# A change to a kernel

A Trainium2 kernel in raw Bass. Each change is traced through the code before it is run; then its result is given, and at the end why.

## The inputs

From the reference program:

~~~python
kernel_name = 'mk_gnn_resnorm_d1_gnn_r8_8547be'
_drawn_inputs = setup_inputs
def setup_inputs(seed: int=0):
    np.random.seed(seed)
    _w = jnp.asarray
    def _rec_inputs():
        import jax
        import jax.numpy as jnp
        _gk = jax.random.key(seed)
        x = -0.0001006 + 1 * jax.random.normal(jax.random.fold_in(_gk, 1), (12500, 96), jnp.float32)
        _s = jax.random.randint(jax.random.fold_in(_gk, 2), (200000,), 0, 12500, jnp.int32)
        _d = jax.random.randint(jax.random.fold_in(_gk, 3), (200000,), 0, 12500, jnp.int32)
        _loop = jnp.arange(12500, dtype=jnp.int32)
        src = jnp.concatenate([_s, _d, _loop])
        dst = jnp.concatenate([_d, _s, _loop])
        _o = jnp.argsort(dst, stable=True)
        src = src[_o]
        dst = dst[_o]
        edge_attr_96 = 5.93493e-05 + 1.00006 * jax.random.normal(jax.random.fold_in(_gk, 11), (412500, 96), jnp.float32)
        return (x, src, dst, edge_attr_96)
    x, src, dst, edge_attr_96 = _rec_inputs()
    def _L0_gnn_setup():
        import jax, jax.numpy as jnp
        import numpy as np
        N_NODES = 6250
        N_EDGES = 100000
        IN_DIM = 96
        NUM_HEADS = 8
        HEAD_DIM = IN_DIM // NUM_HEADS
        key = jax.random.key(seed)
        ks = jax.random.split(key, 11)
        s = 1.0 / np.sqrt(IN_DIM)
        return {'x': jax.random.normal(ks[0], (N_NODES, IN_DIM), dtype=jnp.float32), 'edge_index': jax.random.randint(ks[1], (2, N_EDGES), 0, N_NODES, dtype=jnp.int64), 'edge_attr': jax.random.normal(ks[2], (N_EDGES, IN_DIM), dtype=jnp.float32), 'Wq': jax.random.normal(ks[3], (IN_DIM, IN_DIM), dtype=jnp.float32) * s, 'bq': jax.random.normal(ks[4], (IN_DIM,), dtype=jnp.float32) * s, 'Wk': jax.random.normal(ks[5], (IN_DIM, IN_DIM), dtype=jnp.float32) * s, 'bk': jax.random.normal(ks[6], (IN_DIM,), dtype=jnp.float32) * s, 'We': jax.random.normal(ks[7], (IN_DIM, IN_DIM), dtype=jnp.float32) * s, 'be': jax.random.normal(ks[8], (IN_DIM,), dtype=jnp.float32) * s, 'Wv': jax.random.normal(ks[9], (IN_DIM, IN_DIM), dtype=jnp.float32) * s, 'bv': jax.random.normal(ks[10], (IN_DIM,), dtype=jnp.float32) * s}
    _L0_gnn_all = _L0_gnn_setup()
    _L0_gnn_in = {k: v for k, v in _L0_gnn_all.items() if k in ('Wq', 'bq', 'Wk', 'bk', 'We', 'be', 'Wv', 'bv')}
    del _L0_gnn_all
    return {'x': x, 'src': src, 'dst': dst, 'edge_attr_96': edge_attr_96, 'L0_gnn_Wq': _L0_gnn_in['Wq'], 'L0_gnn_bq': _L0_gnn_in['bq'], 'L0_gnn_Wk': _L0_gnn_in['Wk'], 'L0_gnn_bk': _L0_gnn_in['bk'], 'L0_gnn_We': _L0_gnn_in['We'], 'L0_gnn_be': _L0_gnn_in['be'], 'L0_gnn_Wv': _L0_gnn_in['Wv'], 'L0_gnn_bv': _L0_gnn_in['bv']}
def setup_inputs(seed=0):
    import zlib
    import numpy as np
    out = dict(_drawn_inputs(seed))
    spreads = {}
    factors = {}
    for name, (base, spread) in spreads.items():
        noise = np.random.default_rng([zlib.crc32(name.encode()), seed]).standard_normal(out[name].shape)
        drawn = base * np.exp(spread * noise) if base else spread * noise
        out[name] = jnp.asarray(drawn.astype(out[name].dtype))
    for name, factor in factors.items():
        out[name] = (out[name] * factor).astype(out[name].dtype)
    return out
~~~

## The kernel

This version passes the check below. Parts that the changes do not touch are left out, as marked.

~~~python
from contextlib import ExitStack
import concourse.bass as bass
from concourse import mybir
ALU = mybir.AluOpType
ACT = mybir.ActivationFunctionType
AX_X = mybir.AxisListType.X
F32 = mybir.dt.float32
BF16 = mybir.dt.bfloat16
I32 = mybir.dt.int32
I16 = mybir.dt.int16
P = 128
HEADS = 8
G = 4
CHUNK = P * G
WIN = 32
WIN_SHIFT = 5
PARTS = 3
SUM_LAG = 5
DEPTH = 4
MSG_RING = 8
OUT_RING = 8
TURN_DST = 9
SQ = 32
SEL = WIN * PARTS
SEL_READ = 106
SEL_LOAD = 102
RING = 8
HALF = RING // 2
EA_RING = 16
EA_GROUP = 4
EA_AHEAD = 16
IDX_RING = 16
IDX_GROUP = 4
IDX_AHEAD = 8
NP = 125
NP16 = 112
BATCH = 4
NOWHERE = -1.0e6
def at_least(engine, sem, value):
    if not (isinstance(value, int) and value <= 0):
        engine.wait_ge(sem, value)
def run_steps(engine, step, chunks, lag, round_values=None, lead=0, unroll=RING, ahead=0):
    rounds = (chunks - 1 - ahead) // unroll
    for s in range(-lead, unroll):
        step(s, s % unroll, None)
    with engine.Fori(1, rounds) as i:
        values = [None] * unroll if round_values is None else round_values(i)
        for u in range(unroll):
            step(i * unroll + u, u, values[u])
    for s in range(rounds * unroll, chunks + lag):
        step(s, s % unroll, None)
def run_batches(engine, step, batches, lag, shift=0, unroll=4):
    rounds = (batches - 1 - shift) // unroll
    for b in range(unroll + shift):
        step(b, b % unroll)
    with engine.Fori(1, rounds) as i:
        for u in range(unroll):
            step(i * unroll + u + shift, (u + shift) % unroll)
    for b in range(rounds * unroll + shift, batches + lag):
        step(b, b % unroll)
def gnn_kernel(nc, x, src, dst, edge_attr, Wq, bq, Wk, bk, We, be, Wv, bv, out):
    N, D = x.shape
    E = src.shape[0]
    HD = D // HEADS
    DA = D + 1
    DZ = D + HEADS
    C = (E + CHUNK - 1) // CHUNK
    FULL = E // CHUNK
    DUP = C * CHUNK - E
    NQ = 115
    NJ = FULL // NQ
    TILES = N // NP
    N_PAD = (N + WIN + P - 1) // P * P
    QSCALE = float(HD) ** -0.5
    EPS_LN = 1e-5
    assert NQ * NJ == FULL and FULL == C - 1 and NP * TILES == N
    BATCHES = TILES // BATCH
    assert TILES % BATCH == 0 and BATCHES % 4 == 1 and 1 << WIN_SHIFT == WIN
    assert N_PAD < 1 << 15 and SEL <= P
    assert G * D + WIN <= 512 and D % SQ == 0 and P % SQ == 0 and BATCH * max(DZ, NP) <= 512 and NQ * G <= 512 and BATCH % 2 == 0
    kv_dram = nc.dram_tensor("kv_table", (N, 2 * D), F32)
    q_dram = nc.dram_tensor("q_table", (N_PAD * PARTS, D), BF16)
    dst16_dram = nc.dram_tensor("dst_by_chunk", (C * CHUNK,), I16)
    base_dram = nc.dram_tensor("chunk_base", (C,), I32)
    extra_dram = nc.dram_tensor("chunk_extra_windows", (C,), I32)
    with ExitStack() as ctx:
        def sb(name, shape, dt=F32):
            return ctx.enter_context(nc.sbuf_tensor(name, shape, dt))
        def sem(name):
            return ctx.enter_context(nc.semaphore(name))
        iota_i = sb("iota_i", [P, P], I32)
        part_i = sb("part_i", [P, 1], I32)
        iota = sb("iota", [P, P])
# ... lines 94 to 104 left out
        ea = ea_mem[0:D, :].rearrange("p (c e) -> p c e", e=CHUNK)
# ... lines 106 to 109 left out
        msg_mem = sb("msg_mem", [P, MSG_RING * G * DZ])
        msg = msg_mem[:, :].rearrange("p (c g f) -> p c g f", g=G, f=DZ)
# ... lines 112 to 131 left out
        rel = sb("rel", [P, C * G])
# ... lines 133 to 136 left out
        eaT = sb("eaT", [DA, DEPTH, CHUNK])
        away = sb("away", [SEL, 2, CHUNK], BF16)
        ohT = sb("ohT", [SEL, MSG_RING, CHUNK], BF16)
        oh = sb("oh", [P, DEPTH, G, WIN])
        kqe = sb("kqe", [P, G, D])
        raw_score = sb("raw_score", [P, G * HEADS])
        score = sb("score", [P, 2, G * HEADS])
# ... lines 144 to 147 left out
        x_res = spare[:, 0:4 * BATCH * D].rearrange("p (u j d) -> p u j d", j=BATCH, d=D)
        y = kv_mem[:, 0:OUT_RING * BATCH * D].rearrange("p (u j d) -> p u j d", j=BATCH, d=D)
        z_inv = sb("z_inv", [P, 2, BATCH, HEADS])
        y_stats = sb("y_stats", [P, 2, BATCH, 6])
        mean_var = sb("mean_var", [P, 2, BATCH, 2])
        eps = sb("eps", [P, 1])
        std = sb("std", [P, 2, BATCH])
        std_inv = sb("std_inv", [P, 2, BATCH])
        shift = sb("shift", [P, 2, BATCH])
        bank = [ctx.enter_context(nc.psum_tensor(f"bank{i}", [P, 512], F32)) for i in range(8)]
        e_ps = [bank[i][:, 0:G * D] for i in range(DEPTH)]
        sum_ps = [bank[i][0:DZ, G * D:G * D + WIN] for i in range(DEPTH)]
        q_ps = bank[DEPTH:2 * DEPTH]
        iota_made = sem("iota_made")
        ident_step = sem("ident_step")
        ident_ready = sem("ident_ready")
        ones_ready = sem("ones_ready")
        zero_set = sem("zero_set")
        w_kvq_in = sem("w_kvq_in")
        w_e_in = sem("w_e_in")
        dst_in = sem("dst_in")
        src_in = sem("src_in")
        src_end_in = sem("src_end_in")
        src_float = sem("src_float")
        src_turned = sem("src_turned")
# ... lines 173 to 209 left out
        pe_step = sem("pe_step")
        ea_turned = sem("ea_turned")
# ... lines 212 to 217 left out
        exp_done = sem("exp_done")
        msg_ready = sem("msg_ready")
# ... lines 220 to 261 left out
        NODE_PARTS = [(0, NP16), (NP16, NP)]
        def landed_half(engine, c, u):
            if isinstance(c, int):
                engine.wait_ge(dst_b_in[u // HALF], 16 * (c // RING + 1))
            else:
                engine.wait_ge(dst_b_in[u // HALF], (c - u) * (16 // RING) + 16)
        def landed(engine, sems, c, u, per_load):
            if isinstance(c, int):
                engine.wait_ge(sems[u], per_load * (c // RING + 1))
            else:
                engine.wait_ge(sems[u], (c - u) * (per_load // RING) + per_load)
        IN_TAB = "these tables hold a chunk's least destination and how many further windows it has"
        def load_bases(engine, first):
            return nc.values_load_multi_w_load_instructions(
                base_tab[0:1, bass.ds(first, RING)], engines=(engine.engine,), min_val=0, max_val=N - 1,
                skip_runtime_bounds_check_because=IN_TAB)[1]
        def taken(engine, sem, value=1):
            engine.wait_ge(sem, value)
            engine.sem_clear(sem)
        f_looked = sem("f_looked")
        def further_pass(engine, chunk, every=None):
            reach = engine.value_load(most[0:1, 0:1], min_val=0, max_val=N // WIN)
            with engine.If(reach > 0):
                with engine.Fori(0, C) as c:
                    if every is not None:
                        every(c)
                    extra = engine.value_load(extra_tab[0:1, bass.ds(c, 1)], min_val=0, max_val=N // WIN)
                    with engine.If(extra > 0):
                        chunk(c, extra)
                    engine.sem_inc(f_looked, 1)
        def wait_all(engine, sems):
            for u in range(4):
                engine.wait_ge(sems[u], 32 * ((BATCHES - u + 3) // 4))
        def wait_batch(engine, sems, b, u):
            ring = len(sems)
            engine.wait_ge(sems[u], 32 * (b // ring + 1) if isinstance(b, int) else (b - u) * (32 // ring) + 32)
        def within(node):
            return nc.s_assert_within(node, 0, N - 1, skip_runtime_bounds_check_because=
                                      "a chunk's windows end with the one that holds its greatest destination")
        def load_edges(engine, s, g):
            count = min(EA_GROUP, C - s) if isinstance(s, int) else EA_GROUP
            whole = count - 1 if isinstance(s, int) and s + count == C else count
            parts = [(s * CHUNK, g * EA_GROUP, whole)] + ([(E - CHUNK, g * EA_GROUP + whole, 1)] if whole < count else [])
            for edge, slot, chunks in parts:
                for k in range(0, D, SQ):
                    engine.dma_start(ea[k:k + SQ, slot:slot + chunks, :].rearrange("i c (b f) -> i (c b) f", f=SQ),
                                     edge_attr[bass.ds(edge, chunks * CHUNK), k:k + SQ].rearrange(
                                         "(b i) f -> i b f", i=SQ)).then_inc(ea_in[g], 16)
        def landed_edges(engine, c, u):
            if isinstance(c, int):
                last = c // EA_GROUP == (C - 1) // EA_GROUP
                engine.wait_ge(ea_in[u // EA_GROUP], 16 * (D // SQ) * (c // EA_RING + (2 if last else 1)))
            else:
                engine.wait_ge(ea_in[u // EA_GROUP], (c - u) * (16 * (D // SQ) // EA_RING) + 16 * (D // SQ))
        def load_destinations(engine, s, h):
            count = min(HALF, C - s) if isinstance(s, int) else HALF
            engine.dma_start(dst_b[:, h * HALF:h * HALF + count, :], dst16_dram[bass.ds(s * CHUNK, count * CHUNK)].rearrange(
                "(a c r) -> a c r", a=1, c=count).to_broadcast((SEL_LOAD, count, CHUNK))).then_inc(dst_b_in[h], 16)
        def load_x(engine, b, h):
            for lo, hi in NODE_PARTS:
                engine.dma_start(x_in[lo:hi, h, :, :], x_t[lo:hi, bass.ds(b * BATCH, BATCH), :]).then_inc(x_in_landed[h], 16)
# ... lines 323 to 325 left out
            def node_batch(b, u):
                if not isinstance(b, int) or 4 <= b < BATCHES:
                    sp.wait_ge(x_turned, b - 3)
                    load_x(sp, b, u)
                if not isinstance(b, int) or b >= 3:
                    m, um = b - 3, (u - 3) % 4
                    sp.wait_ge(kv_evac_act, m + 1)
                    sp.wait_ge(kv_evac_dve, m + 1)
                    for lo, hi in NODE_PARTS:
                        sp.dma_start(kv_t[lo:hi, bass.ds(m * BATCH, BATCH), :], kv_out[lo:hi, um, :, :]).then_inc(kv_stored[um], 16)
# ... lines 336 to 342 left out
            def load_queries(u, base):
                sp.dma_start(q_win[:, u, :], q_dram[bass.ds(base * PARTS, SEL_READ), :]).then_inc(q_win_in[u], 16)
            def half_round(s, h, bases):
                sp.wait_ge(pe_step, s - HALF)
                sp.sem_inc(loads_allowed, 1)
                for k in range(min(HALF, C - s) if isinstance(s, int) else HALF):
                    base = sp.value_load(base_tab[0:1, bass.ds(s + k, 1)], min_val=0, max_val=N - 1) if bases is None else bases[k]
                    load_queries(h * HALF + k, base)
# ... lines 351 to 356 left out
            def store_queries(b, u):
                sp.wait_ge(q_parts_ready, b + 1)
                for lo, hi in NODE_PARTS:
                    sp.dma_start(q_t[lo:hi, bass.ds(b * BATCH, BATCH), :, :], q_out[lo:hi, u, :, :, :]).then_inc(q_stored[u], 16)
# ... lines 361 to 377 left out
            def first_edge_of(c):
                return nc.s_assert_within(c * CHUNK - (c // (C - 1)) * DUP, 0, E - CHUNK,
                                          skip_runtime_bounds_check_because="c is below C")
            def further(c, extra):
                base = sp.value_load(base_tab[0:1, bass.ds(c, 1)], min_val=0, max_val=N - 1)
                first_edge = first_edge_of(c)
                for k in range(0, D, SQ):
                    sp.dma_start(ea[k:k + SQ, 0, :].rearrange("i (b f) -> i b f", f=SQ),
                                 edge_attr[bass.ds(first_edge, CHUNK), k:k + SQ].rearrange("(b i) f -> i b f", i=SQ)).then_inc(f_ea_in, 16)
                sp.dma_start(dst_b[0:SEL, 0, :], dst16_dram[bass.ds(c * CHUNK, CHUNK)].rearrange(
                    "(a r) -> a r", a=1).to_broadcast((SEL, CHUNK))).then_inc(f_dst_in, 16)
                sp.dma_start(q_win[0:SEL, 0, :], q_dram[bass.ds(base * PARTS, SEL), :]).then_inc(f_q_win_in, 16)
                with sp.Fori(0, extra) as j:
                    taken(sp, f_load_go)
                    row = within(base + (j + 1) * WIN)
                    sp.dma_start(q_win[0:SEL, 0, :], q_dram[bass.ds(row * PARTS, SEL), :]).then_inc(f_q_win_in, 16)
                taken(sp, f_chunk_done)
            def load_res(b, u):
                for lo, hi in NODE_PARTS:
                    sp.dma_start(x_res[lo:hi, u, :, :], x_t[lo:hi, bass.ds(b * BATCH, BATCH), :]).then_inc(x_res_in[u], 16)
# ... lines 398 to 402 left out
            def output(b, u):
                if not isinstance(b, int) or 1 <= b and b + 3 < BATCHES:
                    sp.wait_ge(res_added, b)
                    load_res(b + 3, (u + 3) % 4)
                if not isinstance(b, int) or b >= 2:
                    v = (u - 2) % OUT_RING
                    sp.wait_ge(y_ready, b - 1)
                    for lo, hi in NODE_PARTS:
                        sp.dma_start(out_t[lo:hi, bass.ds((b - 2) * BATCH, BATCH), :], y[lo:hi, v, :, :]).then_inc(y_stored[v], 16)
# ... lines 412 to 415 left out
        def _(pool):
# ... lines 417 to 456 left out
            pool.dma_start(base_dram[0:FULL].rearrange("(q j) -> q j", j=NJ), lohi_i[0:NQ, 0, :]).then_inc(range_stored, 16)
            pool.dma_start(extra_dram[0:FULL].rearrange("(q j) -> q j", j=NJ), lohi_i[0:NQ, 3, :]).then_inc(range_stored, 16)
            pool.dma_start(base_dram[FULL:C].rearrange("(a r) -> a r", a=1), lohi_end_i[:, 0:1]).then_inc(range_stored, 16)
            pool.dma_start(extra_dram[FULL:C].rearrange("(a r) -> a r", a=1), lohi_end_i[:, 3:4]).then_inc(range_stored, 16)
            pool.wait_ge(range_stored, 64)
            pool.dma_start(base_tab[:, :], base_dram.rearrange("(a c) -> a c", a=1)).then_inc(tabs_in, 16)
            pool.dma_start(extra_tab[:, :], extra_dram.rearrange("(a c) -> a c", a=1)).then_inc(tabs_in, 16)
            pool.dma_start(base_all[:, :], base_dram.rearrange("(a c) -> a c", a=1).to_broadcast((P, C))).then_inc(tabs_in, 16)
            wait_all(pool, kv_stored)
            def step(s, u, _):
                slot = u % RING
                at_least(pool, msg_ready, s - RING + 1)
                if u % IDX_GROUP == 0:
                    pool.wait_ge(src_copied, s + IDX_GROUP if not isinstance(s, int) else min(s + IDX_GROUP, C))
                pool.sem_inc(slots_taken, 1)
                for g in range(G):
                    pool.indirect_dma_start(kv[:, slot, g, :], None, kv_dram[:, :],
                                            bass.IndirectOffsetOnAxis(ap=src_idx[:, u, g:g + 1], axis=0)
                                            ).then_inc(kv_in[slot], 16)
            run_steps(pool, step, C, 0, unroll=IDX_RING)
            def gather(c):
                taken(pool, f_src_in)
                for g in range(G):
                    pool.indirect_dma_start(kv[:, 0, g, :], None, kv_dram[:, :],
                                            bass.IndirectOffsetOnAxis(ap=src_idx[:, 0, g:g + 1], axis=0)
                                            ).then_inc(f_kv_in, 16)
            def further(c, extra):
                pool.sem_inc(f_looked, 1)
            pool.wait_ge(most_ready, 1)
            further_pass(pool, further, gather)
            def finish(b, u):
                if not isinstance(b, int) or b < BATCHES:
                    pool.wait_ge(y_attended, b + 1)
                    wait_batch(pool, x_res_in, b, u % 4)
                    nc.gpsimd.tensor_tensor(y[0:NP, u, :, :], y[0:NP, u, :, :], x_res[0:NP, u % 4, :, :], ALU.add).then_inc(res_added, 1)
                if not isinstance(b, int) or b >= 2:
                    w = u % 2
                    pool.wait_ge(std_inverted, b - 1)
                    nc.gpsimd.tensor_tensor(shift[0:NP, w, :], zero[0:NP, 0:1].to_broadcast((NP, BATCH)), mean_var[0:NP, w, :, 0],
                                            ALU.subtract).then_inc(mean_negated, 1)
                    pool.wait_ge(mean_negated, b - 1)
                    nc.gpsimd.tensor_tensor(shift[0:NP, w, :], shift[0:NP, w, :], std_inv[0:NP, w, :], ALU.mult).then_inc(coef_ready, 1)
            run_batches(pool, finish, BATCHES, 2, 0, OUT_RING)
        @block.tensor
        def _(pe):
# ... lines 502 to 527 left out
            def turn(j, nat, ps, turned):
                for g in range(G):
                    last = nc.tensor.transpose(ps[:, g * NQ:(g + 1) * NQ],
                                               nat[:, j * CHUNK + g * P:j * CHUNK + (g + 1) * P], ident[0:NQ, 0:NQ])
                last.then_inc(turned, 1)
# ... lines 533 to 543 left out
            def query_batch(b, u):
                at_least(pe, q_first_off, b - 3)
                for j in range(BATCH):
                    last = nc.tensor.matmul(bank[2 + u][0:NP, j * D:(j + 1) * D], xT[:, (b * BATCH + j) * NP:(b * BATCH + j + 1) * NP],
                                            w_kvq[:, 2 * D:3 * D], start=True, stop=True)
                last.then_inc(q_done, 1)
# ... lines 550 to 559 left out
            def step(s, u, _):
                n, v, w = s - SUM_LAG, u % DEPTH, (u - SUM_LAG) % MSG_RING
                projecting = not isinstance(s, int) or s < C
                summing = not isinstance(s, int) or n >= 0
                if projecting:
                    pe.wait_ge(ea_turned, s + 1)
                    for g in range(G):
                        if g == 1:
                            pe.wait_ge(ohT_built, s + 1)
                        nc.tensor.matmul(e_ps[v][:, g * D:(g + 1) * D], eaT[:, v, g * P:(g + 1) * P],
                                         w_e[:, :], start=True, stop=True)
                    landed(pe, q_win_in, s, u, 16)
                    for g in range(G):
                        last = nc.tensor.matmul(q_ps[v][:, g * D:(g + 1) * D], ohT[:, u, g * P:(g + 1) * P], q_win[0:SEL, u, :],
                                                start=(g == 0), stop=(g == G - 1), skip_group_check=True)
                else:
                    pe.wait_ge(msg_ready, n + 1)
                if summing:
                    for g in range(G):
                        last = nc.tensor.matmul(sum_ps[v], msg[:, w, g, :], oh[:, w % DEPTH, g, :],
                                                start=(g == 0), stop=(g == G - 1), skip_group_check=True)
                last.then_inc(pe_step, 1)
            run_steps(pe, step, C, SUM_LAG)
            def further(c, extra):
                def add_queries(first):
                    taken(pe, f_ohT_built)
                    taken(pe, f_q_win_in, 16)
                    for g in range(G):
                        last = nc.tensor.matmul(q_ps[0][:, g * D:(g + 1) * D], away[:, 0, g * P:(g + 1) * P], q_win[0:SEL, 0, :],
                                                start=first and g == 0, stop=(g == G - 1), skip_group_check=True)
                    last.then_inc(f_q_added, 1)
                taken(pe, f_turned)
                for g in range(G):
                    last = nc.tensor.matmul(e_ps[0][:, g * D:(g + 1) * D], eaT[:, 0, g * P:(g + 1) * P], w_e[:, :],
                                            start=True, stop=True)
                last.then_inc(f_e_ready, 1)
                add_queries(True)
                with pe.Fori(0, extra) as j:
                    add_queries(False)
                taken(pe, f_msg_ready)
                with pe.Fori(0, extra) as j:
                    taken(pe, f_oh_built)
                    for g in range(G):
                        last = nc.tensor.matmul(sum_ps[1], msg[:, 0, g, :], oh[:, 0, g, :],
                                                start=(g == 0), stop=(g == G - 1))
                    last.then_inc(f_sums_ready, 1)
                    taken(pe, f_acc_added)
                pe.sem_inc(f_chunk_done, 1)
                pe.sem_inc(f_chunk_done_act, 1)
# ... lines 609 to 612 left out
            def turn_back(b, u):
                h = u % 2
                at_least(pe, y_attended, b - 1)
                for j in range(BATCH):
                    last = nc.tensor.transpose(bank[h][0:NP, j * DZ:(j + 1) * DZ], acc_cols[:, b * BATCH + j, :], ident[0:DZ, 0:DZ])
                last.then_inc(acc_turned, 1)
# ... lines 619 to 621 left out
        def _(act):
# ... lines 623 to 626 left out
            def node_batch(b, u):
                h = u % 2
                if not isinstance(b, int) or b < BATCHES:
                    act.wait_ge(x_turned, b + 1)
                    nc.scalar.copy(xT[0:D, bass.ds(b * (BATCH * NP), BATCH * NP)], bank[h][0:D, 0:BATCH * NP]).then_inc(x_copied, 1)
                if not isinstance(b, int) or b >= 1:
                    m, um = b - 1, (u - 1) % 4
                    if not isinstance(b, int) or m >= 4:
                        wait_batch(act, kv_stored, m - 4, um)
                    act.wait_ge(kv_done, m * 2 + 1)
                    nc.scalar.copy(kv_out[0:NP, um, 0:2, :], bank[2 + 2 * (1 - h)][0:NP, 0:4 * D].rearrange(
                        "p (j d) -> p j d", d=2 * D)).then_inc(kv_evac_act, 1)
            run_batches(act, node_batch, BATCHES, 1, 1)
            def copy_sources(s, u):
                count = max(0, min(IDX_GROUP, C - s)) if isinstance(s, int) else IDX_GROUP
                if count > 0:
                    nc.scalar.copy(src_idx[:, u:u + count, :], src_tab[:, bass.ds(s * G, count * G)].rearrange(
                        "p (c g) -> p c g", g=G)).then_inc(src_copied, count)
# ... lines 645 to 647 left out
            def query_batch(b, u):
                if not isinstance(b, int) or b < BATCHES:
                    act.wait_ge(q_done, b + 1)
                    if not isinstance(b, int) or b >= 4:
                        wait_batch(act, q_stored, b - 4, u)
                    nc.scalar.copy(q_out[0:NP, u, :, 0, :], bank[2 + u][0:NP, 0:BATCH * D].rearrange(
                        "p (j d) -> p j d", d=D)).then_inc(q_first, 1)
                if not isinstance(b, int) or b >= 1:
                    act.wait_ge(q_first_off, b)
                    nc.scalar.copy(q_out[0:NP, (u - 1) % 4, :, 1, :], q_rest[0:NP, (u - 1) % 2, :, :]).then_inc(q_second, 1)
            act.wait_ge(zero_set, 1)
            run_batches(act, query_batch, BATCHES, 1, 1)
            act.wait_ge(node_id_ready, 1)
            def step(s, u, _):
                m, t, w = s - 1, s + DEPTH, (u + DEPTH) % RING
                if not isinstance(s, int) or 0 <= m < C:
                    act.wait_ge(score_ready, m + 1)
                    nc.scalar.activation(msg[:, (u - 1) % MSG_RING, :, D:DZ],
                                         score[:, (u - 1) % 2, :].rearrange("p (g h) -> p g h", g=G), ACT.Exp).then_inc(exp_done, 1)
                if not isinstance(s, int) or t < C:
                    if w % HALF == 0:
                        landed_half(act, t, w)
                    nc.scalar.activation(away[:, u % 2, :], dst_b[0:SEL, w, :], ACT.Abs,
                                         bias=minus_id[:, bass.ds(t, 1)]).then_inc(away_done, 1)
                    act.wait_ge(away_done, t + 1)
                    nc.scalar.activation(ohT[:, w, :], away[:, u % 2, :], ACT.Relu, bias=1.0, scale=-1.0).then_inc(ohT_built, 1)
                    if isinstance(s, int) and s == -1:
                        nc.scalar.copy(accT[:, N // 2:N], zero[:, 0:1].to_broadcast((P, N - N // 2))).then_inc(acc_zeroed, 1)
                    if w % HALF == HALF - 1 and (not isinstance(t, int) or t + HALF + 1 < C):
                        load_destinations(act, t + HALF + 1, w // HALF)
                if u % IDX_GROUP == 0 and (not isinstance(s, int) or s >= 0):
                    copy_sources(s + IDX_AHEAD, (u + IDX_AHEAD) % IDX_RING)
                if u % EA_GROUP == EA_AHEAD % EA_GROUP and (not isinstance(s, int) or 0 <= s and s + EA_AHEAD < C):
                    if isinstance(s, int) and s == 0:
                        act.wait_ge(ea_turned, EA_GROUP)
                        act.wait_ge(pe_step, 1)
                    load_edges(act, s + EA_AHEAD, (u + EA_AHEAD) % EA_RING // EA_GROUP)
            run_steps(act, step, C, 1, lead=DEPTH, unroll=IDX_RING, ahead=EA_AHEAD + EA_GROUP)
            def further(c, extra):
                taken(act, f_score_ready)
                nc.scalar.activation(msg[:, 0, :, D:DZ], score[:, 0, :].rearrange("p (g h) -> p g h", g=G),
                                     ACT.Exp).then_inc(f_exp_done, 1)
                taken(act, f_chunk_done_act)
            def sources(c):
                nc.scalar.copy(src_idx[:, 0, :], src_tab[:, bass.ds(c * G, G)]).then_inc(f_src_in, 1)
                act.wait_ge(f_kv_in, (c + 1) * (16 * G))
            act.wait_ge(most_ready, 1)
            further_pass(act, further, sources)
            act.wait_ge(eps_set, 1)
            def output(b, u):
                if not isinstance(b, int) or 1 <= b <= BATCHES:
                    h = (u - 1) % 2
                    act.wait_ge(var_ready, b)
                    nc.scalar.activation(std[0:NP, h, :], mean_var[0:NP, h, :, 1], ACT.Sqrt, bias=eps[0:NP, 0:1]).then_inc(rooted, 1)
                if not isinstance(b, int) or b >= 2:
                    v = (u - 2) % OUT_RING
                    act.wait_ge(coef_ready, b - 1)
                    for j in range(BATCH):
                        last = nc.scalar.activation(y[0:NP, v, j, :], y[0:NP, v, j, :], ACT.Identity,
                                                    scale=std_inv[0:NP, v % 2, j:j + 1], bias=shift[0:NP, v % 2, j:j + 1])
                    last.then_inc(y_ready, 1)
            run_batches(act, output, BATCHES, 2, 0, OUT_RING)
        @block.vector
        def _(dve):
            nc.vector.memset(eps[:, :], EPS_LN).then_inc(eps_set, 1)
            nc.vector.memset(zero[:, :], 0.0).then_inc(zero_set, 1)
            dve.wait_ge(iota_made, 3)
            nc.vector.tensor_copy(iota[:, :], iota_i[:, :]).then_inc(ident_step, 1)
            nc.vector.tensor_copy(part[:, :], part_i[:, :]).then_inc(ident_step, 1)
            nc.vector.tensor_scalar(sel_row_i[:, :], sel_row_i[:, :], 9, None, ALU.logical_shift_right).then_inc(ident_step, 1)
            dve.wait_ge(ident_step, 3)
            nc.vector.tensor_copy(sel_row[:, :], sel_row_i[:, :]).then_inc(ident_step, 1)
            nc.vector.tensor_tensor(ident[:, :], iota[:, :], part[:, 0:1].to_broadcast((P, P)), ALU.is_equal).then_inc(ident_ready, 1)
            dve.wait_ge(w_kvq_in, 16 * 6)
            nc.vector.tensor_scalar(w_kvq[:, 2 * D:3 * D], w_kvq[:, 2 * D:3 * D], QSCALE, None, ALU.mult).then_inc(w_q_scaled, 1)
            rows = dst_nat.rearrange("q (j r) -> q j r", j=NJ)
            rel_v, src_v = [tab[:, 0:FULL * G].rearrange("p (q j g) -> p q j g", j=NJ, g=G) for tab in (rel, src_tab)]
            def node_batch(m):
                if m >= 4:
                    wait_batch(dve, kv_stored, m - 4, m % 4)
                dve.wait_ge(kv_done, m * 2 + 2)
                nc.vector.tensor_copy(kv_out[0:NP, m % 4, 2:4, :], bank[2 + 2 * (m % 2) + 1][0:NP, 0:4 * D].rearrange(
                    "p (j d) -> p j d", d=2 * D)).then_inc(kv_evac_dve, 1)
            def destinations(j):
                if j == 0:
                    dve.wait_ge(dst_float, 1)
                nc.vector.tensor_reduce(lohi[0:NQ, 0, j:j + 1], rows[:, j, :], AX_X, ALU.min).then_inc(range_step, 1)
                dve.wait_ge(dst_turned, j + 1)
                ps = bank[6][:, 0:G * NQ].rearrange("p (g q) -> p q g", g=G)
                nc.vector.tensor_copy(rel_v[:, :, j, :], ps).then_inc(rel_made, 1)
            def sources(j):
                nc.vector.tensor_reduce(lohi[0:NQ, 1, j:j + 1], rows[:, j, :], AX_X, ALU.max).then_inc(range_step, 1)
                dve.wait_ge(src_turned, j + 1)
                ps = bank[7][:, 0:G * NQ].rearrange("p (g q) -> p q g", g=G)
                nc.vector.tensor_copy(src_v[:, :, j, :], ps).then_inc(src_made, 1)
            def ends():
                dve.wait_ge(ends_in, 32)
                nc.vector.tensor_reduce(lohi_end[:, 0:1], dst_end_row, AX_X, ALU.min).then_inc(range_step, 1)
                nc.vector.tensor_reduce(lohi_end[:, 1:2], dst_end_row, AX_X, ALU.max).then_inc(range_step, 1)
                nc.vector.tensor_copy(rel[:, FULL * G:C * G], dst_end[:, :]).then_inc(rel_made, 1)
                dve.wait_ge(src_end_in, 16)
                nc.vector.tensor_copy(src_tab[:, FULL * G:C * G], src_end[:, :]).then_inc(src_made, 1)
            def ranges():
                reduced = 2 * NJ + 2
                dve.wait_ge(range_step, reduced)
                nc.vector.tensor_copy(lohi_i[0:NQ, 0, :], lohi[0:NQ, 0, :]).then_inc(range_step, 1)
                nc.vector.tensor_tensor(lohi_i[0:NQ, 2, :], lohi[0:NQ, 1, :], lohi[0:NQ, 0, :], ALU.subtract).then_inc(range_step, 1)
                nc.vector.tensor_copy(lohi_end_i[:, 0:1], lohi_end[:, 0:1]).then_inc(range_step, 1)
                nc.vector.tensor_tensor(lohi_end_i[:, 2:3], lohi_end[:, 1:2], lohi_end[:, 0:1], ALU.subtract).then_inc(range_step, 1)
                dve.wait_ge(range_step, reduced + 4)
                nc.vector.tensor_scalar(lohi_i[0:NQ, 3, :], lohi_i[0:NQ, 2, :], WIN_SHIFT, None, ALU.logical_shift_right).then_inc(range_step, 1)
                dve.wait_ge(range_step, reduced + 5)
                nc.vector.tensor_scalar(lohi_end_i[:, 3:4], lohi_end_i[:, 2:3], WIN_SHIFT, None, ALU.logical_shift_right).then_inc(range_ready, 1)
            def tables():
                dve.wait_ge(tabs_in, 48)
                nc.vector.tensor_reduce(most[:, :], extra_tab[:, :], AX_X, ALU.max).then_inc(most_ready, 1)
                dve.wait_ge(most_ready, 1)
                dve.wait_ge(rel_made, NJ + 1)
                nc.vector.tensor_scalar(minus_id[:, :], base_all[0:SEL, :], sel_row[0:SEL, 0:1], -1.0,
                                        ALU.add, ALU.mult).then_inc(node_id_ready, 1)
                rel_cg = rel[:, :].rearrange("p (c g) -> p c g", g=G)
                nc.vector.tensor_tensor(rel_cg, rel_cg, base_all[:, :].unsqueeze(2).to_broadcast((P, C, G)),
                                        ALU.subtract).then_inc(node_id_ready, 1)
                dve.wait_ge(node_id_ready, 2)
                repeated = [min(P, DUP - g * P) for g in range(G) if g * P < DUP]
                for g, rows in enumerate(repeated):
                    nc.vector.memset(rel[0:rows, FULL * G + g:FULL * G + g + 1], NOWHERE).then_inc(node_id_ready, 1)
                dve.wait_ge(node_id_ready, 2 + len(repeated))
            for b in range(1, BATCHES + 1):
# ... lines 777 to 786 left out
            def query_batch(b, u):
                if not isinstance(b, int) or b < BATCHES:
                    dve.wait_ge(q_first, b + 1)
                    at_least(dve, q_parts_ready, b - 1)
                    nc.vector.tensor_tensor(q_rest[0:NP, u % 2, :, :], bank[2 + u][0:NP, 0:BATCH * D].rearrange("p (j d) -> p j d", d=D),
                                            q_out[0:NP, u, :, 0, :], ALU.subtract).then_inc(q_first_off, 1)
                if not isinstance(b, int) or b >= 1:
                    dve.wait_ge(q_second, b)
                    nc.vector.tensor_tensor(q_out[0:NP, (u - 1) % 4, :, 2, :], q_rest[0:NP, (u - 1) % 2, :, :],
                                            q_out[0:NP, (u - 1) % 4, :, 1, :], ALU.subtract).then_inc(q_parts_ready, 1)
            for b in range(BATCHES + 1):
                query_batch(b, b % 4)
                if b == BATCHES // 2:
                    tables()
            def step(s, u, base):
                a, m, n, t = s, s - 1, s - SUM_LAG, s + DEPTH
                ua, um, v = u % RING, (u - 1) % RING, u % DEPTH
                scores = not isinstance(s, int) or 0 <= a < C
                messages = not isinstance(s, int) or 0 <= m < C
                sums = not isinstance(s, int) or n >= 0
                if not isinstance(s, int) or s >= 0:
                    dve.wait_ge(pe_step, a + 1)
                if messages:
                    nc.vector.tensor_tensor(oh[:, um % DEPTH, :, :], iota[:, 0:WIN].unsqueeze(1).to_broadcast((P, G, WIN)),
                                            rel[:, bass.ds(m * G, G)].unsqueeze(2).to_broadcast((P, G, WIN)),
                                            ALU.is_equal)
                if not isinstance(s, int) or 1 <= a <= C:
                    dve.wait_ge(score_ready, a)
                elif a > C:
                    dve.wait_ge(acc_added, n)
                if isinstance(s, int) and n == 0:
                    dve.wait_ge(acc_zeroed, 3)
                if sums:
                    if base is None:
                        base = dve.value_load(base_tab[0:1, bass.ds(n, 1)], min_val=0, max_val=N - 1)
                    acc = accT[0:DZ, bass.ds(base, WIN)]
                    nc.vector.tensor_tensor(acc, sum_ps[v], acc, ALU.add).then_inc(acc_added, 1)
                if scores:
                    landed(dve, kv_in, a, ua, 16 * G)
                    nc.vector.tensor_tensor(kqe[:, :, :], kv[:, ua, :, 0:D],
                                            q_ps[v][:, 0:G * D].rearrange("p (g d) -> p g d", g=G), ALU.mult).then_inc(kq_done, 1)
                    dve.wait_ge(kq_done, a + 1)
                    nc.vector.tensor_tensor(kqe[:, :, :], kqe[:, :, :],
                                            e_ps[v].rearrange("p (g d) -> p g d", g=G), ALU.mult).then_inc(kqe_done, 1)
                if scores:
                    dve.wait_ge(kqe_done, a + 1)
                    nc.vector.tensor_reduce(raw_score[:, :], kqe[:, :, :].rearrange("p g (h d) -> p (g h) d", d=HD),
                                            AX_X, ALU.add).then_inc(heads_summed, 1)
                if messages:
                    dve.wait_ge(exp_done, m + 1)
                    nc.vector.tensor_tensor(msg[:, um % MSG_RING, :, 0:D].rearrange("p g (h d) -> p g h d", d=HD),
                                            kv[:, um, :, D:2 * D].rearrange("p g (h d) -> p g h d", d=HD),
                                            msg[:, um % MSG_RING, :, D:DZ].unsqueeze(3).to_broadcast((P, G, HEADS, HD)),
                                            ALU.mult).then_inc(msg_ready, 1)
                if not isinstance(s, int) or t < C:
                    w = (u + DEPTH) % EA_RING
                    if w % EA_GROUP == 0:
                        landed_edges(dve, t, w)
                    nc.vector.transpose(eaT[0:D, v, :], ea[:, w, :]).then_inc(ea_turned, 1)
                if isinstance(s, int) and s == -1:
                    nc.vector.memset(accT[:, 0:N // 2], 0.0).then_inc(acc_zeroed, 1)
                if scores:
                    dve.wait_ge(heads_summed, a + 1)
                    nc.vector.tensor_scalar(score[:, ua % 2, :], raw_score[:, :], -5.0, 5.0, ALU.max, ALU.min).then_inc(score_ready, 1)
            run_steps(dve, step, C, SUM_LAG, lambda i: [base for k in range(2) for base in load_bases(dve, i * EA_RING + k * RING - SUM_LAG)],
                      lead=DEPTH, unroll=EA_RING, ahead=DEPTH + EA_GROUP)
            def further(c, extra):
                base = dve.value_load(base_tab[0:1, bass.ds(c, 1)], min_val=0, max_val=N - 1)
                def find_queries():
                    taken(dve, f_id_set)
                    nc.vector.tensor_tensor(f_ohT, dst_b[0:SEL, 0, :], f_node_id[:, 0:1].to_broadcast((SEL, CHUNK)),
                                            ALU.is_equal).then_inc(f_ohT_built, 1)
                    taken(dve, f_q_added)
                nc.vector.tensor_scalar(f_node_id[:, :], minus_id[:, bass.ds(c, 1)], -1.0, None, ALU.mult).then_inc(f_id_set, 1)
                taken(dve, f_ea_in, 16 * (D // SQ))
                nc.vector.transpose(eaT[0:D, 0, :], ea[:, 0, :]).then_inc(f_turned, 1)
                taken(dve, f_dst_in, 16)
                find_queries()
                with dve.Fori(0, extra) as j:
                    dve.sem_inc(f_load_go, 1)
                    nc.vector.tensor_scalar(f_node_id[:, :], f_node_id[:, :], float(WIN), None, ALU.add).then_inc(f_id_set, 1)
                    find_queries()
                dve.wait_ge(f_kv_in, (c + 1) * (16 * G))
                nc.vector.tensor_tensor(kqe[:, :, :], kv[:, 0, :, 0:D],
                                        q_ps[0][:, 0:G * D].rearrange("p (g d) -> p g d", g=G), ALU.mult).then_inc(f_kq_done, 1)
                taken(dve, f_kq_done)
                taken(dve, f_e_ready)
                nc.vector.tensor_tensor(kqe[:, :, :], kqe[:, :, :],
                                        e_ps[0].rearrange("p (g d) -> p g d", g=G), ALU.mult).then_inc(f_kqe_done, 1)
                taken(dve, f_kqe_done)
                nc.vector.tensor_reduce(raw_score[:, :], kqe[:, :, :].rearrange("p g (h d) -> p (g h) d", d=HD),
                                        AX_X, ALU.add).then_inc(f_heads_summed, 1)
                taken(dve, f_heads_summed)
                nc.vector.tensor_scalar(score[:, 0, :], raw_score[:, :], -5.0, 5.0, ALU.max, ALU.min).then_inc(f_score_ready, 1)
                taken(dve, f_exp_done)
                nc.vector.tensor_tensor(msg[:, 0, :, 0:D].rearrange("p g (h d) -> p g h d", d=HD),
                                        kv[:, 0, :, D:2 * D].rearrange("p g (h d) -> p g h d", d=HD),
                                        msg[:, 0, :, D:DZ].unsqueeze(3).to_broadcast((P, G, HEADS, HD)),
                                        ALU.mult).then_inc(f_msg_ready, 1)
                nc.vector.tensor_copy(f_rel[:, :], rel[:, bass.ds(c * G, G)]).then_inc(f_rel_set, 1)
                taken(dve, f_rel_set)
                with dve.Fori(0, extra) as j:
                    nc.vector.tensor_scalar(f_rel[:, :], f_rel[:, :], float(-WIN), None, ALU.add).then_inc(f_rel_set, 1)
                    taken(dve, f_rel_set)
                    nc.vector.tensor_tensor(f_oh, iota[:, 0:WIN].unsqueeze(1).to_broadcast((P, G, WIN)),
                                            f_rel[:, :].unsqueeze(2).to_broadcast((P, G, WIN)),
                                            ALU.is_equal).then_inc(f_oh_built, 1)
                    taken(dve, f_sums_ready)
                    acc = accT[0:DZ, bass.ds(within(base + (j + 1) * WIN), WIN)]
                    nc.vector.tensor_tensor(acc, sum_ps[1], acc, ALU.add).then_inc(f_acc_added, 1)
            further_pass(dve, further)
            def output(b, u):
# ... lines 899 to 904 left out
                if first:
                    dve.wait_ge(acc_turned, b + 1)
                    nc.vector.tensor_scalar(zi, sums[:, :, D:DZ], 1e-6, None, ALU.add).then_inc(z_step, 1)
                if first:
                    dve.wait_ge(z_step, 2 * b + 1)
                    nc.vector.reciprocal(zi, zi).then_inc(z_step, 1)
                if first:
# ... lines 912 to 914 left out
                    nc.vector.tensor_tensor(yb.rearrange("p j (h d) -> p j h d", d=HD),
                                            sums[:, :, 0:D].rearrange("p j (h d) -> p j h d", d=HD),
                                            zi.unsqueeze(3).to_broadcast((NP, BATCH, HEADS, HD)), ALU.mult).then_inc(y_attended, 1)
                if second:
                    dve.wait_ge(res_added, b)
# ... lines 920 to 936 left out
_INS = ['x', 'src', 'dst', 'edge_attr_96', 'L0_gnn_Wq', 'L0_gnn_bq', 'L0_gnn_Wk', 'L0_gnn_bk',
        'L0_gnn_We', 'L0_gnn_be', 'L0_gnn_Wv', 'L0_gnn_bv']
def kernel(**inputs):
# ... lines 940 to 945 left out
    for name in _INS:
        a = _np.ascontiguousarray(inputs[name])
        arrays[f"in_{name}_dram"] = a
        args.append(nc.dram_tensor(f"in_{name}_dram", a.shape, _mybir.dt.from_np(a.dtype), kind="ExternalInput").ap())
    args.append(nc.dram_tensor("out_0_dram", inputs["x"].shape, _mybir.dt.float32, kind="ExternalOutput").ap())
# ... lines 951 to 954 left out
~~~

## The check

Each version is built for the chip and then run in the instruction-level simulator with its race detector on. The run must end, and the outputs must be finite and agree with the reference within bounds. A version can fail by a data race, a semaphore race, a deadlock, NaN or inf, wrong values, a read of memory that it has not written, or a refusal by the build. The simulator fills memory that was never written with NaN and refuses most reads of bytes that still belong to an earlier tile.

## Change 1, to the kernel above

~~~diff
--- before.py
+++ after.py
@@ -17,6 +17,7 @@
 PARTS = 3
 SUM_LAG = 5
 DEPTH = 4
+TURN_LEAD = 3
 MSG_RING = 8
 OUT_RING = 8
 TURN_DST = 9
@@ -28,7 +29,7 @@
 HALF = RING // 2
 EA_RING = 16
 EA_GROUP = 4
-EA_AHEAD = 16
+EA_AHEAD = 15
 IDX_RING = 16
 IDX_GROUP = 4
 IDX_AHEAD = 8
@@ -77,7 +78,7 @@
     BATCHES = TILES // BATCH
     assert TILES % BATCH == 0 and BATCHES % 4 == 1 and 1 << WIN_SHIFT == WIN
     assert N_PAD < 1 << 15 and SEL <= P
-    assert G * D + WIN <= 512 and D % SQ == 0 and P % SQ == 0 and BATCH * max(DZ, NP) <= 512 and NQ * G <= 512 and BATCH % 2 == 0
+    assert G * D + 2 * WIN + G * HEADS <= 512 and D % SQ == 0 and P % SQ == 0 and BATCH * max(DZ, NP) <= 512 and NQ * G <= 512 and BATCH % 2 == 0
     kv_dram = nc.dram_tensor("kv_table", (N, 2 * D), F32)
     q_dram = nc.dram_tensor("q_table", (N_PAD * PARTS, D), BF16)
     dst16_dram = nc.dram_tensor("dst_by_chunk", (C * CHUNK,), I16)
@@ -157,6 +158,8 @@
         bank = [ctx.enter_context(nc.psum_tensor(f"bank{i}", [P, 512], F32)) for i in range(8)]
         e_ps = [bank[i][:, 0:G * D] for i in range(DEPTH)]
         sum_ps = [bank[i][0:DZ, G * D:G * D + WIN] for i in range(DEPTH)]
+        weight_ps = [bank[i][:, G * D + WIN:G * D + WIN + G * HEADS] for i in range(DEPTH)]
+        column_ps = [bank[i][:, G * D + WIN + G * HEADS:G * D + 2 * WIN + G * HEADS] for i in range(DEPTH)]
         q_ps = bank[DEPTH:2 * DEPTH]
         iota_made = sem("iota_made")
         ident_step = sem("ident_step")
@@ -662,8 +665,9 @@
                 m, t, w = s - 1, s + DEPTH, (u + DEPTH) % RING
                 if not isinstance(s, int) or 0 <= m < C:
                     act.wait_ge(score_ready, m + 1)
+                    nc.scalar.activation(weight_ps[(u - 1) % DEPTH], score[:, (u - 1) % 2, :], ACT.Exp).then_inc(exp_done, 1)
                     nc.scalar.activation(msg[:, (u - 1) % MSG_RING, :, D:DZ],
-                                         score[:, (u - 1) % 2, :].rearrange("p (g h) -> p g h", g=G), ACT.Exp).then_inc(exp_done, 1)
+                                         score[:, (u - 1) % 2, :].rearrange("p (g h) -> p g h", g=G), ACT.Exp)
                 if not isinstance(s, int) or t < C:
                     if w % HALF == 0:
                         landed_half(act, t, w)
@@ -677,10 +681,7 @@
                         load_destinations(act, t + HALF + 1, w // HALF)
                 if u % IDX_GROUP == 0 and (not isinstance(s, int) or s >= 0):
                     copy_sources(s + IDX_AHEAD, (u + IDX_AHEAD) % IDX_RING)
-                if u % EA_GROUP == EA_AHEAD % EA_GROUP and (not isinstance(s, int) or 0 <= s and s + EA_AHEAD < C):
-                    if isinstance(s, int) and s == 0:
-                        act.wait_ge(ea_turned, EA_GROUP)
-                        act.wait_ge(pe_step, 1)
+                if (u + EA_AHEAD) % EA_GROUP == 0 and (not isinstance(s, int) or 0 <= s and s + EA_AHEAD < C):
                     load_edges(act, s + EA_AHEAD, (u + EA_AHEAD) % EA_RING // EA_GROUP)
             run_steps(act, step, C, 1, lead=DEPTH, unroll=IDX_RING, ahead=EA_AHEAD + EA_GROUP)
             def further(c, extra):
@@ -798,18 +799,16 @@
                 query_batch(b, b % 4)
                 if b == BATCHES // 2:
                     tables()
+            for i in range(DEPTH):
+                nc.vector.tensor_copy(column_ps[i], iota[:, 0:WIN])
             def step(s, u, base):
-                a, m, n, t = s, s - 1, s - SUM_LAG, s + DEPTH
+                a, m, n, t = s, s - 1, s - SUM_LAG, s + TURN_LEAD
                 ua, um, v = u % RING, (u - 1) % RING, u % DEPTH
                 scores = not isinstance(s, int) or 0 <= a < C
                 messages = not isinstance(s, int) or 0 <= m < C
                 sums = not isinstance(s, int) or n >= 0
                 if not isinstance(s, int) or s >= 0:
                     dve.wait_ge(pe_step, a + 1)
-                if messages:
-                    nc.vector.tensor_tensor(oh[:, um % DEPTH, :, :], iota[:, 0:WIN].unsqueeze(1).to_broadcast((P, G, WIN)),
-                                            rel[:, bass.ds(m * G, G)].unsqueeze(2).to_broadcast((P, G, WIN)),
-                                            ALU.is_equal)
                 if not isinstance(s, int) or 1 <= a <= C:
                     dve.wait_ge(score_ready, a)
                 elif a > C:
@@ -834,22 +833,25 @@
                                             AX_X, ALU.add).then_inc(heads_summed, 1)
                 if messages:
                     dve.wait_ge(exp_done, m + 1)
+                    nc.vector.tensor_tensor(oh[:, um % DEPTH, :, :], column_ps[um % DEPTH].unsqueeze(1).to_broadcast((P, G, WIN)),
+                                            rel[:, bass.ds(m * G, G)].unsqueeze(2).to_broadcast((P, G, WIN)),
+                                            ALU.is_equal)
                     nc.vector.tensor_tensor(msg[:, um % MSG_RING, :, 0:D].rearrange("p g (h d) -> p g h d", d=HD),
                                             kv[:, um, :, D:2 * D].rearrange("p g (h d) -> p g h d", d=HD),
-                                            msg[:, um % MSG_RING, :, D:DZ].unsqueeze(3).to_broadcast((P, G, HEADS, HD)),
-                                            ALU.mult).then_inc(msg_ready, 1)
+                                            weight_ps[um % DEPTH].rearrange("p (g h) -> p g h", g=G).unsqueeze(3).to_broadcast(
+                                                (P, G, HEADS, HD)), ALU.mult).then_inc(msg_ready, 1)
                 if not isinstance(s, int) or t < C:
-                    w = (u + DEPTH) % EA_RING
+                    w = (u + TURN_LEAD) % EA_RING
                     if w % EA_GROUP == 0:
                         landed_edges(dve, t, w)
-                    nc.vector.transpose(eaT[0:D, v, :], ea[:, w, :]).then_inc(ea_turned, 1)
+                    nc.vector.transpose(eaT[0:D, w % DEPTH, :], ea[:, w, :]).then_inc(ea_turned, 1)
                 if isinstance(s, int) and s == -1:
                     nc.vector.memset(accT[:, 0:N // 2], 0.0).then_inc(acc_zeroed, 1)
                 if scores:
                     dve.wait_ge(heads_summed, a + 1)
                     nc.vector.tensor_scalar(score[:, ua % 2, :], raw_score[:, :], -5.0, 5.0, ALU.max, ALU.min).then_inc(score_ready, 1)
             run_steps(dve, step, C, SUM_LAG, lambda i: [base for k in range(2) for base in load_bases(dve, i * EA_RING + k * RING - SUM_LAG)],
-                      lead=DEPTH, unroll=EA_RING, ahead=DEPTH + EA_GROUP)
+                      lead=TURN_LEAD, unroll=EA_RING, ahead=DEPTH + EA_GROUP)
             def further(c, extra):
                 base = dve.value_load(base_tab[0:1, bass.ds(c, 1)], min_val=0, max_val=N - 1)
                 def find_queries():
~~~

### Trace

1. The diff, in order.
   - Constants: `TURN_LEAD = 3` is new, and `EA_AHEAD` goes from 16 to 15.
   - The assert now bounds 384 + 64 + 32 = 480 columns per bank.
   - New PSUM views in banks 0-3: `weight_ps` at columns 416-447 and `column_ps` at 448-479.
   - ScalarE: exp is written twice, to `weight_ps` with `exp_done`, then to `msg[..., D:DZ]` with no increment.
   - ScalarE: the edge load moves to steps with `(u + EA_AHEAD) % EA_GROUP == 0`, and two waits at s == 0 go.
   - VectorE: four copies fill `column_ps`. `oh` is built after `exp_done` from PSUM. The message multiply reads `weight_ps`. The transpose runs 3 chunks ahead instead of 4, into `eaT[w % DEPTH]`.

2. Sizes. E = 412500, so C = 806 and FULL = 805 = 115·7. A bank holds 512 fp32 columns, and the views end at 480. Both VectorE instructions have one PSUM input each (`column_ps` with `rel`, `weight_ps` with `kv`), within the Trainium skill's limit of one PSUM tensor input. The ScalarE write to PSUM is fp32, which is legal.

3. Is `column_ps` written before it is read, and does it survive? The copies come after the query loop on VectorE, whose last `q_first` wait follows the node batches on ScalarE's queue; that matters because x batches filled columns 0-499 of banks 0 and 1. PE step 0 needs `ea_turned` 1, incremented at VectorE step -3, after the copies. Later matmuls with start clear only written bits, not data (the Trainium skill's PSUM page), and no printed matmul in the main loop names columns 448-479. The first `oh` is at step 1, after VectorE has waited on its own later `score_ready`. This closes.

4. Does the `weight_ps` write share a bank with an access in flight? For chunk m it goes to bank m%4 after `score_ready` m+1. That increment ends VectorE step m, so its reads of `sum_ps[m%4]` and `e_ps[m%4]` are done, and pe_step ≥ m+1. VectorE step m turned chunk m+3, so PE can reach step m+3 at most, using banks (m+1)%4 to (m+3)%4. PE step m+4 needs `ea_turned` m+5, from VectorE step m+1, after the multiply that waited on `exp_done` m+1. VectorE step m+1 reads bank (m+1)%4 first and bank m%4 only after `exp_done`. No collision; the shorter lead provides this.

5. `eaT` and the transposes. Step -3 has u = 13, w = 0, t = 0, slot 0. Step s writes slot (s+3)%4, last read by PE step s-1, and pe_step s+1 has been awaited for s ≥ 0. Steps -3 to -1 fill fresh slots 0 to 2. VectorE has 797//16 = 49 rounds, so dynamic steps end at 783 and the tail turns up to chunk 805. Sound.

6. Edge loads. The first extra load is at s = 1 for chunks 16-19 into slots 0-3. Chunk 3 is turned at VectorE step 0, before `score_ready` 1, which ScalarE step 1 awaits. Generally the load at s overwrites chunks s-1 to s+2; chunk s+2 is turned at step s-1, before `score_ready` s. The removed waits (ea_turned 4, pe_step 1) are implied by `score_ready` 1. ScalarE has 786//16 = 49 rounds; the tail loads at s = 785 (800-803) and s = 789 (804-805, two parts). Group 1 has then had 50 + 2 loads, and `landed_edges` asks for 804//16 + 2 = 52. This agrees.

7. `oh` and `score` reuse. `oh[m%4]` is rewritten at step m+1, with pe_step m+2 met; PE step m+1 was the reader of chunk m-4. The second exp reads `score[m%2]`, rewritten at step m+2 after `exp_done` m+2, which follows that exp on ScalarE's strict FIFO. Both close. The `msg` slot was last read by PE step m-3, already covered by pe_step m+1.

8. Who orders the un-incremented exp write of `msg[..., D:DZ]` before the PE reads it? PE reads `msg[:, w, g, :]`, all DZ columns, at step s for n = s-5. While projecting, it waits `ohT_built` s+1. That comes from ScalarE step s-4 (t = s), whose m is s-5 = n, and the exp stands earlier in that same step. On the in-order ScalarE queue that orders it. For example s = 100: n = 95, ScalarE step 96 writes the columns and then increments `ohT_built` to 101. Closed for s < 806.

9. Does the same hold in the tail, s = 806 to 810? There `projecting` is false, and the only wait is `pe.wait_ge(msg_ready, n + 1)`. At s = 806, n = 801: `msg_ready` 802 comes from VectorE step 802, which waited `exp_done` 802. That increment now sits on the `weight_ps` activation. The write of `msg[:, 1, :, D:DZ]` (801 % 8 = 1) is the next ScalarE instruction and carries no increment.

10. Is there another path into PE for that write? The last `ohT_built` wait, 806, was at PE step 805 and covers ScalarE step 801, whose exp was for chunk 800. The exp for chunk 801 is in step 802, where t = 806 fails `t < C`, so no `ohT_built` follows. VectorE's multiply no longer reads those columns. VectorE's waits in step 802 (pe_step, score_ready, kv_in, kq_done, kqe_done, exp_done, heads_summed) bring no later ScalarE completion. The wait for `exp_done` 803 is in step 803, after `msg_ready` 802.

11. The last trip: s = 810, n = 805. `msg_ready` 806 follows `exp_done` 806, and nothing follows for the second exp of chunk 805. In the old code `exp_done` sat on the `msg` write itself, so `msg_ready` covered it. Five chunks, 801-805, have a ScalarE write and a TensorE read of the same SBUF bytes with no order. In practice VectorE's `oh` and multiply probably take longer than the small exp, so values may come out right, but that is timing, not an order.

12. Deadlock check: PE step s needs VectorE step s-3 and ScalarE step s-4; VectorE step s needs PE step s and ScalarE step s; ScalarE step s needs VectorE step s-1. No cycle. Parts of the kernel, `node_batch` and `output` are left out, but the main loop's deciding lines are printed.

13. Weighing: bank sharing, rings, loads and counts close. The one open place is the tail read of `msg[..., D:DZ]`, unordered on every schedule, so a happens-before race detector should report it. The forecast is a data race, with a pass possible only if the detector judged by actual timing.

Verdict before the run: it fails with a data race (chance of passing: 15 in 100).

### Result

The version failed with a data race.

~~~text
RaceCondition: Single-core race (core 0)
READ(msg_mem) without proper synchronization with prior op WRITE(msg_mem) which is Activation instruction #4322, but this READ is only synchronized with Activation instructions through #4321.
Prior Instruction I-3650 : ACT Activation out=[dt.float32@msg_mem_set+512:[[3328, 128], [104, 4], [1, 8]]] in=[dt.float32@score_set+32:[[64, 128], [1, 32]], 0, 1, 0] func=ActivationFunctionType.Exp 
Current Instruction I-2590 :  PE Matmult wait:S[msg_ready]>=802 out=[dt.float32@bank2_set+384:[[512, 104], [1, 32]]] in=[dt.float32@oh_set+128:[[512, 128], [1, 32]], dt.float32@msg_mem_set+416:[[3328, 128], [1, 104]]] start_tensor_calc=True stop_tensor_calc=False tile_size=(128, 128) tile_position=(0, 0) 
~~~

## Trying a fix

Steps 9-11 found it: #4321 is the `weight_ps` exp carrying `exp_done`, #4322 the `msg` write, I-2590 chunk 801's read. The increment must follow both writes. Step 4's bank guard also lapses in the tail: PE step 806 may enter bank 2 before chunk 802's weights are consumed.

~~~diff
--- before.py
+++ after.py
@@ -577,5 +577,5 @@
                                                 start=(g == 0), stop=(g == G - 1), skip_group_check=True)
                 else:
-                    pe.wait_ge(msg_ready, n + 1)
+                    pe.wait_ge(msg_ready, min(n + 2, C))
                 if summing:
                     for g in range(G):
@@ -666,7 +666,7 @@
                 if not isinstance(s, int) or 0 <= m < C:
                     act.wait_ge(score_ready, m + 1)
-                    nc.scalar.activation(weight_ps[(u - 1) % DEPTH], score[:, (u - 1) % 2, :], ACT.Exp).then_inc(exp_done, 1)
                     nc.scalar.activation(msg[:, (u - 1) % MSG_RING, :, D:DZ],
                                          score[:, (u - 1) % 2, :].rearrange("p (g h) -> p g h", g=G), ACT.Exp)
+                    nc.scalar.activation(weight_ps[(u - 1) % DEPTH], score[:, (u - 1) % 2, :], ACT.Exp).then_inc(exp_done, 1)
                 if not isinstance(s, int) or t < C:
                     if w % HALF == 0:
~~~

With `exp_done` on the later ScalarE instruction, `msg_ready` covers both exponentials through the in-order queue. The tail wait becomes 803, 804, 805, 806, 806, so bank s%4 is free of chunk s-4's accesses. VectorE step 806 needs only `pe_step` 807, which PE step 806 gives after `msg_ready` 803, so no cycle arises. The remaining risk is a hidden fault in the further pass or the left-out output lines, which the first failure never reached. Chance of passing: 88 in 100.

The patched version passed the check.

The run confirms that the simulator's race is gone; the patched version was not run on a chip. Swapping the exps cures that race, but `exp_done` now waits for both. PE steps 806-809 now wait for the `msg_ready` of the next VectorE step; no run tested that hunk alone, so no run shows whether the check needs it. The forecast's "needs only `pe_step` 807" is false: VectorE step 806 also waits `score_ready` 806 and `exp_done` 806.

## Why change 1 failed

A semaphore increment on a compute instruction covers that instruction and the compute instructions before it on the same in-order queue, never a later one; the message shows the checker counting this way, and the Trainium skill's PSUM page calls the ScalarE queue strict FIFO. Before the change, `exp_done` sat on the `msg` exp itself.

The bank guard has a rule of its own: by that page, two engines may not access one PSUM bank and quadrant at once, disjoint columns included. In the tail this is a hazard in the code that no run reported. Hunk 1 alone would still leave chunk 805's exp unordered, since min(807, 806) = 806 (not run).

On a chip the order rests on timing, since VectorE's two operations probably outlast a 32-element exp; harm is unclear.

The trace in hindsight. The forecast before the first run was right. Steps 8 to 11 decided it.

Step 4 is false in the tail: "PE step m+4 needs `ea_turned` m+5". From step 806 PE waits only `msg_ready` n + 1 = m, which precedes `score_ready` m + 1 and the write of `weight_ps[m % 4]`. For m = 802 to 805 PE can be in bank m % 4 at the same time as ScalarE or VectorE. In step 13 "bank sharing" and "the one open place" fall with it, while its rings, loads and counts stand, and step 12's "PE step s needs VectorE step s-3" is s-4 there. The patched version answers this with `min(n + 2, C)`.

The failing run stopped at the first race, and no run had the exps swapped without the longer wait, so whether the check would report the bank conflict is not known.

To carry over. When a change moves a semaphore increment to a new instruction, recheck every reader that relied on it for the old write, and do so separately for drain steps, where the waits of the steady loop (here `ohT_built` and `ea_turned`) are absent.
